# Shifted-window transformer block: layer norms, biased window attention, residuals and MLP

A Trainium2 kernel in raw Bass, and a series of changes to it. Each change is traced through the code, then its result is given.

`swin_block` gives each engine its own instruction stream, and explicit semaphores are the only order between the streams. A unit is 16 windows of 49 tokens; `rounds` walks the units with stages offset by up to seven iterations, and each iteration has eight sub-steps `k`, one for each pair of windows. The sync engine loads tokens and spreads high and low fp16 parts of queries and keys into the double-buffered `qp` and `kp`, the tensor engine computes scores in both orientations into `S` and `ST`, and the vector engine takes row maxima from `S`. GpSimd multiplies those maxima into `nmd`, a matmul adds them to `ST`, the scalar engine takes the exponential, and `times_v` multiplies by values held in the four-deep ring `vx`. The four PSUM banks of `M` are shared in turn by the projections, the transposes and the MLP, with a wait on the previous reader in front of each new use.

## The inputs

The reference program's inputs, by name, type and shape:

~~~text
x: float32 [32, 56, 56, 64]
L0_conv_norm1_w: float32 [64]
L0_conv_norm1_b: float32 [64]
L0_conv_qkv_w: float32 [192, 64]
L0_conv_proj_w: float32 [64, 64]
L0_conv_proj_b: float32 [64]
L0_conv_cpb_w1: float32 [128, 2]
L0_conv_cpb_b1: float32 [128]
L0_conv_cpb_w2: float32 [8, 128]
L0_conv_h_times: float32 []
L0_conv_pow_para: float32 []
L0_conv_ws_scalar: float32 []
L0_conv_ws_scalar2: float32 []
L0_conv_norm2_w: float32 [64]
L0_conv_norm2_b: float32 [64]
L0_conv_fc1_w: float32 [256, 64]
L0_conv_fc1_b: float32 [256]
L0_conv_fc2_w: float32 [64, 256]
L0_conv_fc2_b: float32 [64]
~~~

## The kernel

This version passes the check below.

~~~python
from contextlib import ExitStack
import numpy as np
import concourse.bass as bass
from concourse import mybir
F32 = mybir.dt.float32
F16 = mybir.dt.float16
ACT = mybir.ActivationFunctionType
ALU = mybir.AluOpType
AX_X = mybir.AxisListType.X
WIN = 7
N = WIN * WIN
SHIFT = 3
HEADS = 8
D = 8
C = HEADS * D
HID = 4 * C
PAIRS = 4
W0 = 64
R = W0 + N
RM = R + 8
T = PAIRS * 2 * N
UP = 2 * PAIRS
UT = 2 * T
HT = UT // 2
HK = HEADS * N
SPAN = 2 * WIN - 1
KEYS = N - 1
BIAS = 2 * KEYS
HALF = KEYS // 2
VC = 2 * D + 2
EPS = 1e-5
U = 8
NVEC = 23 + SPAN
NWT = 896
RING = 4
LAG = 4
FIRST = 7
def swin_block(nc, x, c_vec, c_weights, c_projb, c_keys, c_diag, c_shift, out):
    NSB = x.shape[0]
    ctx = ExitStack()
    with ctx:
        def sb(name, shape, dt=F32):
            return ctx.enter_context(nc.sbuf_tensor(name, shape, dt))
        def ps(name, shape):
            return ctx.enter_context(nc.psum_tensor(name, shape, F32))
        def sem(name):
            return ctx.enter_context(nc.semaphore(name))
        vec = sb("vec", [128, NVEC])
        weights = sb("weights", [128, NWT])
        diag = sb("diag", [RM, 2 * 4, N], F16)
        shiftw = sb("shiftw", [RM, 4, 3, N], F16)
        projb = sb("projb", [R, C])
        n1w, n1b, n2w, n2b, fc2b, lopart, cpbb1 = (vec[:, n:n + 1] for n in range(7))
        b1 = vec[:, 7:9]
        cpbw1 = vec[:, 9:11]
        cpbw2 = vec[:, 11:11 + HEADS]
        scal = vec[:, 19:23]
        line = vec[:, 23:23 + SPAN]
        ident = weights[:, 0:128]
        wqk = weights[:, 128:256]
        wproj = weights[:, 256:384]
        w1 = weights[:, 384:640]
        wv = weights[:, 640:768].rearrange("c (e f) -> c e f", e=2)
        w2 = weights[:, 768:896].rearrange("k (a c) -> k a c", a=2)
        st = sb("st", [128, 12, 4])
        tab = sb("tab", [128, 8, SPAN])
        sides = sb("sides", [128, 2, SPAN])
        hidden = sb("hidden", [128, SPAN, SPAN])
        first = sb("first", [W0 + HEADS, N])
        heads = sb("heads", [W0 + HEADS, HALF, N])
        mhalf = sb("mhalf", [R, UP])
        bias_t = sb("bias_t", [BIAS, HEADS, N])
        bias_hi = sb("bias_hi", [BIAS, HEADS, N], F16)
        bias_rows = sb("bias_rows", [BIAS, HEADS, N], F16)
        xin = [sb(f"xin{r}", [R, UP, C]) for r in range(RING)]
        xres = [sb(f"xres{r}", [R, UP, C]) for r in range(RING)]
        sum1 = sb("sum1", [R, UP])
        y0 = sb("y0", [R, UP, C])
        sq1 = sb("sq1", [R, UP, C])
        ss1 = sb("ss1", [R, UP])
        veps1 = sb("veps1", [R, UP])
        rstd1 = sb("rstd1", [R, UP])
        y1 = sb("y1", [R, UP, C])
        yT = sb("yT", [2 * C, UT // 2])
        hl = sb("hl", [128, 2, 2, 2, T // 2], F16)
        qp = [[sb(f"qp{n}{b}", [128, HEADS, T], F16) for b in range(2)] for n in range(2)]
        kp = [[sb(f"kp{n}{b}", [128, HEADS, T], F16) for b in range(2)] for n in range(2)]
        vx = [sb(f"vx{r}", [R, 16, 4, VC]) for r in range(RING)]
        nm = [sb(f"nm{n}", [RM, 2 * 4], F16) for n in range(LAG)]
        nmd = [sb(f"nmd{n}", [RM, 2 * 4, N], F16) for n in range(LAG)]
        pT = [sb(f"pT{n}", [R, 2, 4, N]) for n in range(LAG)]
        rec = sb("rec", [R, 4 * PAIRS, 2])
        on = sb("on", [R, UP, C])
        oT = sb("oT", [2 * C, 4, R])
        sum2 = sb("sum2", [R, UP])
        z0 = sb("z0", [R, UP, C])
        sq2 = sb("sq2", [R, UP, C])
        ss2 = sb("ss2", [R, UP])
        veps2 = sb("veps2", [R, UP])
        rstd2 = sb("rstd2", [R, UP])
        z1 = sb("z1", [R, UP, C])
        zT = sb("zT", [2 * C, UT // 2])
        gl = sb("gl", [128, 2, 2, UT // 2])
        mT = sb("mT", [2 * C, UP, W0])
        res = [sb(f"res{r}", [R, UP * C]) for r in range(2)]
        spread = nc.dram_tensor("spread", [HEADS, KEYS, N], F32, kind="Internal").ap()
        S = ps("S", [128, 512])
        ST = ps("ST", [128, 2, 512])
        O = ps("O", [128, 512])
        M = ps("M", [128, 4, 512])
        c_vec_in = sem("c_vec_in")
        c_weights_in = sem("c_weights_in")
        c_const_in = sem("c_const_in")
        c_keys_in = [[sem(f"c_keys_in{n}{b}") for b in range(2)] for n in range(2)]
        c_zero = sem("c_zero")
        c_blank = sem("c_blank")
        c_values = sem("c_values")
        c_chain = sem("c_chain")
        c_scaled = sem("c_scaled")
        c_act = sem("c_act")
        c_pool = sem("c_pool")
        c_tb = sem("c_tb")
        c_heads = sem("c_heads")
        c_spread = sem("c_spread")
        c_rows_in = sem("c_rows_in")
        c_bias = sem("c_bias")
        c_q = [[sem(f"c_q{n}{b}") for b in range(2)] for n in range(2)]
        s_x = [sem(f"s_x{r}") for r in range(RING)]
        s_sum1 = sem("s_sum1")
        s_y0 = sem("s_y0")
        s_sq1 = sem("s_sq1")
        s_ss1 = sem("s_ss1")
        s_ve1 = sem("s_ve1")
        s_rs1 = sem("s_rs1")
        s_y1 = sem("s_y1")
        s_xres = sem("s_xres")
        s_yTp = sem("s_yTp")
        s_yT = sem("s_yT")
        s_qk = sem("s_qk")
        s_hi = sem("s_hi")
        s_lo = sem("s_lo")
        s_q = [[sem(f"s_q{n}{b}") for b in range(2)] for n in range(2)]
        s_vp = sem("s_vp")
        s_vx = sem("s_vx")
        s_sc = sem("s_sc")
        s_nm = sem("s_nm")
        s_nmd = sem("s_nmd")
        s_sh = sem("s_sh")
        s_e = sem("s_e")
        s_pv = sem("s_pv")
        s_rec = sem("s_rec")
        s_on = sem("s_on")
        s_oTp = sem("s_oTp")
        s_oT = sem("s_oT")
        s_pj = sem("s_pj")
        s_att = sem("s_att")
        s_sum2 = sem("s_sum2")
        s_z0 = sem("s_z0")
        s_sq2 = sem("s_sq2")
        s_ss2 = sem("s_ss2")
        s_ve2 = sem("s_ve2")
        s_rs2 = sem("s_rs2")
        s_z1 = sem("s_z1")
        s_zTp = sem("s_zTp")
        s_zT = sem("s_zT")
        s_f = sem("s_f")
        s_g = sem("s_g")
        s_m = sem("s_m")
        s_mT = sem("s_mT")
        s_mo = sem("s_mo")
        s_res = sem("s_res")
        s_out = [sem(f"s_out{r}") for r in range(2)]
        ZEROED = RING + 2
        BLANK = 4
        VALUES = 3 * RING
        C_EXP, C_BASE, C_HID = 2, 10, 19
        def on_chip(u):
            return not isinstance(u, int) or 0 <= u < NSB
        def later(u, k=1):
            return not isinstance(u, int) or u >= k
        def rounds(eng, body):
            for i in range(-3, FIRST):
                body(i, i % 4)
            last = FIRST + 4 * ((NSB - 3 - FIRST) // 4)
            with eng.Fori(FIRST, last - 3, 4) as i:
                for t in range(4):
                    body(i + t, (FIRST + t) % 4)
            for i in range(last, NSB + 4):
                body(i, i % 4)
        def at_unit(i, k, back):
            return i + (k - back) // U, (k - back) % U
        def loaded(u, r):
            return 8 * u + 32 - 8 * (r % RING)
        block = ctx.enter_context(nc.Block())
        @block.sync
        def _(sp):
            sp.dma_start(vec[:], c_vec).then_inc(c_vec_in, 16)
            def held(value):
                return value if isinstance(value, int) else sp.snap(value)
            def load(u, r):
                src, used = [x[u, w] for w in range(2)], held(u - RING + 1)
                if later(u, RING):
                    sp.wait_ge(s_xres, used)
                else:
                    sp.wait_ge(c_zero, u + 1)
                for w in range(2):
                    sp.dma_start(xin[r % RING][W0 * w:W0 * w + N], src[w]).then_inc(s_x[r % RING], 16)
            def store(u, r):
                dst, made = [out[u, w] for w in range(2)], held(u + 1)
                sp.wait_ge(s_res, made)
                for w in range(2):
                    sp.dma_start(dst[w], res[r % 2][W0 * w:W0 * w + N].rearrange("n (a c) -> n a c", c=C)
                                 ).then_inc(s_out[r % 2], 16)
            def load_weights():
                sp.dma_start(weights[:], c_weights).then_inc(c_weights_in, 16)
            def load_constants():
                for dst, src in ((diag, c_diag), (shiftw, c_shift), (projb, c_projb)):
                    sp.dma_start(dst[:], src).then_inc(c_const_in, 16)
            def load_keys(n):
                for b in range(2):
                    sp.dma_start(kp[n][b][0:BIAS], c_keys).then_inc(c_keys_in[n][b], 16)
            def spread_bias():
                sp.wait_ge(c_heads, 3)
                for half in range(2):
                    sp.dma_start(spread[:, HALF * half:HALF * half + HALF], heads[W0 * half:W0 * half + HEADS]
                                 ).then_inc(c_spread, 16)
                sp.wait_ge(c_spread, 32)
                for half in range(2):
                    sp.dma_start(bias_t[KEYS * half:KEYS * half + KEYS], spread.rearrange("h k q -> k h q")
                                 ).then_inc(c_rows_in, 16)
            def spread_parts(u, r, b):
                if b == 0:
                    made, read = held(u + 1), held(U * u - U)
                    sp.wait_ge(s_lo, made)
                    if later(u, 2):
                        sp.wait_ge(s_sh, read)
                q, k = qp[r % 2][b], kp[r % 2][b]
                for qk, dst, order in ((0, q, (0, 1, 0, 1)), (1, k, (0, 1, 1, 0))):
                    for n, s in enumerate(order):
                        part = hl[C * qk:C * qk + C, s, b].rearrange("m a t -> m (a t)")
                        sp.dma_start(dst[BIAS + D * n:BIAS + D * n + D], part).then_inc(s_q[r % 2][b], 16)
            def body(i, m):
                a, n, g = i + 1, i + 3, i - 4
                if on_chip(n):
                    load(n, m + 3)
                if isinstance(i, int) and i == -3:
                    load_weights()
                if isinstance(i, int) and i == -2:
                    load_constants()
                    load_keys(0)
                    spread_bias()
                if on_chip(g):
                    store(g, m)
                if on_chip(a):
                    spread_parts(a, m + 1, 0)
                    spread_parts(a, m + 1, 1)
                if isinstance(i, int) and i == -1:
                    load_keys(1)
            rounds(sp, body)
            for r in range(2):
                sp.wait_ge(s_out[r], 16 * NSB)
        @block.gpsimd
        def _(pool):
            for r in range(RING):
                nc.gpsimd.memset(xin[r][:], 0.0).then_inc(c_zero, 1)
            nc.gpsimd.memset(mhalf[:], -0.5).then_inc(c_zero, 1)
            nc.gpsimd.memset(mT[:], 0.0).then_inc(c_zero, 1)
            def power_of_distance():
                pool.wait_ge(c_chain, C_BASE)
                nc.gpsimd.tensor_tensor(tab[:, 3, :], tab[:, 2, :], tab[:, 7, :], ALU.pow).then_inc(c_pool, 1)
            def blank_values(r):
                nc.gpsimd.memset(vx[r][:], 0.0).then_inc(c_values, 1)
                pool.wait_ge(c_values, 3 * r + 1)
                nc.gpsimd.memset(vx[r][0:N, :, :, 2 * D:2 * D + 1], 1.0).then_inc(c_values, 1)
                nc.gpsimd.memset(vx[r][W0:W0 + N, :, :, 2 * D + 1:2 * D + 2], 1.0).then_inc(c_values, 1)
                pool.wait_ge(c_values, 3 * r + 3)
            pool.wait_ge(c_zero, ZEROED)
            blank_values(0)
            blank_values(1)
            power_of_distance()
            def shift_rows(u, j):
                g = U * u + j
                pool.wait_ge(s_nm, g + 1)
                if later(u) or j >= LAG:
                    pool.wait_ge(s_sh, g + 1 - LAG)
                nc.gpsimd.tensor_tensor(nmd[j % LAG][:], diag[:], nm[j % LAG][:].unsqueeze(2).broadcast_to([RM, 2 * 4, N]),
                                        ALU.mult).then_inc(s_nmd, 1)
            def ln1_rstd(u):
                pool.wait_ge(s_ve1, u + 1)
                if later(u):
                    pool.wait_ge(s_y1, u)
                nc.gpsimd.tensor_tensor(rstd1[:], veps1[:], mhalf[:], ALU.pow).then_inc(s_rs1, 1)
            def ln1_rows(u):
                pool.wait_ge(s_rs1, u + 1)
                if later(u):
                    pool.wait_ge(s_yTp, u)
                nc.gpsimd.tensor_tensor(y1[:], y0[:], rstd1[:].unsqueeze(2).broadcast_to([R, UP, C]),
                                        ALU.mult).then_inc(s_y1, 1)
            def keep_residual(u, r):
                pool.wait_ge(s_x[r % RING], loaded(u, r))
                if later(u, RING):
                    pool.wait_ge(s_res, u - RING + 1)
                nc.gpsimd.tensor_tensor(xres[r % RING][:], xin[r % RING][:], projb[:].unsqueeze(1).broadcast_to([R, UP, C]),
                                        ALU.add).then_inc(s_xres, 1)
            def ln2_rstd(u):
                pool.wait_ge(s_ve2, u + 1)
                if later(u):
                    pool.wait_ge(s_z1, u)
                nc.gpsimd.tensor_tensor(rstd2[:], veps2[:], mhalf[:], ALU.pow).then_inc(s_rs2, 1)
            def ln2_rows(u):
                pool.wait_ge(s_rs2, u + 1)
                if later(u):
                    pool.wait_ge(s_zTp, u)
                nc.gpsimd.tensor_tensor(z1[:], z0[:], rstd2[:].unsqueeze(2).broadcast_to([R, UP, C]),
                                        ALU.mult).then_inc(s_z1, 1)
            def body(i, m):
                f, n, d = i + 2, i + 3, i - 2
                if isinstance(i, int) and i == 0:
                    blank_values(2)
                    blank_values(3)
                    pool.wait_ge(c_const_in, 48)
                for k in range(U):
                    if k == 0 and on_chip(i):
                        keep_residual(i, m)
                    if on_chip(i):
                        shift_rows(i, k)
                    if k == 1 and on_chip(f):
                        ln1_rows(f)
                    if k == 4 and on_chip(d):
                        ln2_rstd(d)
                        ln2_rows(d)
                    if k == 7 and on_chip(n):
                        ln1_rstd(n)
            rounds(pool, body)
        @block.scalar
        def _(act):
            act.wait_ge(c_vec_in, 16)
            act.wait_ge(c_chain, C_EXP)
            nc.scalar.activation(st[:, 1, :], st[:, 0, :], ACT.Exp, scale=-1.0).then_inc(c_act, 1)
            act.wait_ge(c_act, 1)
            nc.scalar.activation(st[:, 2, 0:3], st[:, 1, 0:3], ACT.Ln, bias=1.0).then_inc(c_act, 1)
            def place_bias(n, b):
                act.wait_ge(c_bias, 1)
                nc.scalar.activation(qp[n][b][0:BIAS].rearrange("p h (w q) -> p h w q", q=N),
                                     bias_rows[:].unsqueeze(2).broadcast_to([BIAS, HEADS, 8, N]), ACT.Copy).then_inc(c_q[n][b], 1)
            def square1(u):
                act.wait_ge(s_y0, u + 1)
                if later(u):
                    act.wait_ge(s_ss1, u)
                nc.scalar.activation(sq1[:], y0[:], ACT.Square).then_inc(s_sq1, 1)
            def high_parts(u, r):
                act.wait_ge(s_qk, u + 1)
                if later(u):
                    for b in range(2):
                        act.wait_ge(s_q[(r + 1) % 2][b], 64 * u + 64 - 64 * ((r + 1) % 2))
                nc.scalar.activation(hl[:, 0].rearrange("m b a t -> m a b t"),
                                     M[:, 0:2, 0:HT].rearrange("m a (b t) -> m a b t", b=2), ACT.Copy).then_inc(s_hi, 1)
            def place_v(u, r):
                act.wait_ge(s_vp, u + 1)
                if not later(u, RING):
                    act.wait_ge(c_values, 3 * u + 3)
                dst = vx[r % RING][:].rearrange("n s h f -> n (s h) f")
                for e in range(2):
                    rows = slice(W0 * e, W0 * e + N)
                    nc.scalar.activation(dst[rows, :, D * e:D * e + D],
                                         M[rows, 2, :].rearrange("n (s d) -> n s d", d=D),
                                         ACT.Copy).then_inc(s_vx, 1)
            def exp(u, j):
                g = U * u + j
                act.wait_ge(s_sh, g + 1)
                if later(u) or j >= LAG:
                    act.wait_ge(s_pv, g + 1 - LAG)
                nc.scalar.activation(pT[j % LAG][:].rearrange("k w h q -> k (w h q)"), ST[0:R, j % 2, 0:HK],
                                     ACT.Exp).then_inc(s_e, 1)
            def evac_oT(u):
                act.wait_ge(s_oTp, u + 1)
                if later(u):
                    act.wait_ge(s_pj, u)
                nc.scalar.activation(oT[:], M[:, 3, :].rearrange("c (p r) -> c p r", p=4)[:, :, 0:R], ACT.Copy).then_inc(s_oT, 1)
            def square2(u):
                act.wait_ge(s_z0, u + 1)
                if later(u):
                    act.wait_ge(s_ss2, u)
                nc.scalar.activation(sq2[:], z0[:], ACT.Square).then_inc(s_sq2, 1)
            def gelu(u, c):
                act.wait_ge(s_f, 2 * u + 1 + c)
                if c == 0 and later(u):
                    act.wait_ge(s_m, u)
                nc.scalar.activation(gl[:, c], M[:, 2 * c:2 * c + 2, 0:HT], ACT.Gelu,
                                     bias=b1[:, c:c + 1]).then_inc(s_g, 1)
            def evac_m(u):
                act.wait_ge(s_m, u + 1)
                if later(u):
                    act.wait_ge(s_mo, u)
                nc.scalar.activation(mT[:, :, 0:N], M[:, 2, 0:HT].rearrange("c (w n) -> c w n", n=N),
                                     ACT.Identity, bias=fc2b[:, 0:1]).then_inc(s_mT, 1)
            def body(i, m):
                a, n, c, d, e = i + 1, i + 3, i - 1, i - 2, i - 3
                if isinstance(i, int) and i == 0:
                    place_bias(0, 1)
                    act.wait_ge(c_zero, ZEROED)
                for k in range(U):
                    if isinstance(i, int) and i == 0 and k in (5, 7):
                        place_bias(1, k // 7)
                    if k == 0 and on_chip(a):
                        high_parts(a, m + 1)
                    if k == 1 and on_chip(a):
                        place_v(a, m + 1)
                    u, j = at_unit(i, k, 2)
                    if on_chip(u):
                        exp(u, j)
                    if k == 0 and on_chip(d):
                        square2(d)
                    if k == 2 and on_chip(e):
                        gelu(e, 0)
                        gelu(e, 1)
                    if k == 3 and on_chip(n):
                        square1(n)
                    if k == 4 and on_chip(c):
                        evac_oT(c)
                    if k == 5 and on_chip(e):
                        evac_m(e)
            rounds(act, body)
        @block.vector
        def _(dve):
            steps = [0]
            def then(ins):
                steps[0] += 1
                ins.then_inc(c_chain, 1)
                dve.wait_ge(c_chain, steps[0])
            V = nc.vector
            V.memset(S[:], -1.0).then_inc(c_blank, 1)
            V.memset(ST[:], 0.0).then_inc(c_blank, 1)
            V.memset(O[:], 1.0).then_inc(c_blank, 1)
            V.memset(M[:], 0.0).then_inc(c_blank, 1)
            dve.wait_ge(c_vec_in, 16)
            then(V.scalar_tensor_tensor(st[:, 0, 0:3], scal[:, 0:3], -1.0, scal[:, 0:3], ALU.mult, ALU.max))
            then(V.tensor_scalar(st[:, 0, 3:4], scal[:, 3:4], 1.0, None, ALU.mult))
            then(V.tensor_scalar(st[:, 3, 0:3], scal[:, 0:3], 0.0, None, ALU.max))
            dve.wait_ge(c_act, 1)
            then(V.tensor_scalar(st[:, 4, 0:1], st[:, 1, 3:4], 1.0, None, ALU.add))
            then(V.reciprocal(st[:, 5, 0:1], st[:, 4, 0:1]))
            then(V.tensor_scalar(tab[:, 7, :], line, 0.0, st[:, 5, 0:1], ALU.mult, ALU.add))
            dve.wait_ge(c_act, 2)
            then(V.tensor_tensor(st[:, 6, 0:3], st[:, 3, 0:3], st[:, 2, 0:3], ALU.add))
            then(V.tensor_scalar(tab[:, 0, :], line, st[:, 6, 0:1], None, ALU.mult))
            then(V.scalar_tensor_tensor(tab[:, 1, :], tab[:, 0, :], -1.0, tab[:, 0, :], ALU.mult, ALU.max))
            then(V.tensor_scalar(tab[:, 2, :], tab[:, 1, :], st[:, 6, 1:2], 1e-6, ALU.mult, ALU.add))
            then(V.reciprocal(st[:, 7, 0:1], st[:, 6, 2:3]))
            then(V.tensor_scalar(tab[:, 4, :], tab[:, 0, :], 0.0, None, ALU.is_lt))
            then(V.tensor_scalar(tab[:, 5, :], tab[:, 0, :], 0.0, None, ALU.is_gt))
            then(V.tensor_tensor(tab[:, 6, :], tab[:, 5, :], tab[:, 4, :], ALU.subtract))
            dve.wait_ge(c_pool, 1)
            then(V.scalar_tensor_tensor(tab[:, 1, :], tab[:, 3, :], st[:, 7, 0:1], tab[:, 6, :], ALU.mult, ALU.mult))
            then(V.tensor_scalar(sides[:, 0, :], tab[:, 1, :], cpbw1[:, 0:1], None, ALU.mult))
            then(V.tensor_scalar(sides[:, 1, :], tab[:, 1, :], cpbw1[:, 1:2], cpbb1, ALU.mult, ALU.add))
            then(V.tensor_tensor(hidden[:], sides[:, 0, :].unsqueeze(2).broadcast_to([128, SPAN, SPAN]),
                                 sides[:, 1, :].unsqueeze(1).broadcast_to([128, SPAN, SPAN]), ALU.add))
            then(V.tensor_scalar(hidden[:], hidden[:], 0.0, None, ALU.max))
            dve.wait_ge(c_weights_in, 16)
            V.tensor_scalar(wqk[:, 0:C], wqk[:, 0:C], float(D) ** -0.5, None, ALU.mult).then_inc(c_scaled, 1)
            def gather_heads():
                dve.wait_ge(c_tb, 1)
                then(V.tensor_copy(first[:], S[0:W0 + HEADS, 0:N]))
                for src, lo, hi in ((S[0:W0 + HEADS, N:10 * N], 0, 9), (ST[0:W0 + HEADS, 0, 0:10 * N], 9, 19),
                                    (ST[0:W0 + HEADS, 1, 0:5 * N], 19, 24)):
                    part = V.tensor_tensor(heads[:, lo:hi, :], src.rearrange("h (k q) -> h k q", q=N),
                                           first[:].unsqueeze(1).broadcast_to([W0 + HEADS, hi - lo, N]), ALU.subtract)
                    part.then_inc(c_heads, 1)
            def place_bias(n, b):
                dve.wait_ge(c_rows_in, 32)
                then(V.tensor_copy(bias_hi[:], bias_t[:]))
                V.scalar_tensor_tensor(bias_rows[:], bias_hi[:], lopart[0:BIAS], bias_t[:], ALU.mult, ALU.add).then_inc(c_bias, 1)
                dve.wait_ge(c_bias, 1)
                V.tensor_copy(qp[n][b][0:BIAS].rearrange("p h (w q) -> p h w q", q=N),
                              bias_rows[:].unsqueeze(2).broadcast_to([BIAS, HEADS, 8, N])).then_inc(c_q[n][b], 1)
            def ln1_sum(u, r):
                dve.wait_ge(s_x[r % RING], loaded(u, r))
                V.tensor_reduce(sum1[:], xin[r % RING][:], AX_X, ALU.add).then_inc(s_sum1, 1)
            def ln1_center(u, r):
                dve.wait_ge(s_sum1, u + 1)
                if later(u):
                    dve.wait_ge(s_y1, u)
                    dve.wait_ge(s_sq1, u)
                V.scalar_tensor_tensor(y0[:], sum1[:].unsqueeze(2).broadcast_to([R, UP, C]), -1.0 / C, xin[r % RING][:],
                                       ALU.mult, ALU.add).then_inc(s_y0, 1)
            def ln1_var(u):
                dve.wait_ge(s_sq1, u + 1)
                V.tensor_reduce(ss1[:], sq1[:], AX_X, ALU.add).then_inc(s_ss1, 1)
                dve.wait_ge(s_ss1, u + 1)
                if later(u):
                    dve.wait_ge(s_rs1, u)
                V.tensor_scalar(veps1[:], ss1[:], 1.0 / C, EPS, ALU.mult, ALU.add).then_inc(s_ve1, 1)
            def evac_yT(u):
                dve.wait_ge(s_yTp, u + 1)
                if later(u):
                    dve.wait_ge(s_vp, u)
                V.tensor_scalar(yT[:].rearrange("c (p w n) -> c p w n", p=4, w=2),
                                M[:, 1, :].rearrange("c (p w n) -> c p w n", w=2, n=W0)[:, :, :, 0:N], n1w[:, 0:1], n1b[:, 0:1], ALU.mult, ALU.add).then_inc(s_yT, 1)
            def low_parts(u):
                dve.wait_ge(s_hi, u + 1)
                V.tensor_tensor(hl[:, 1].rearrange("m b a t -> m a b t"),
                                M[:, 0:2, 0:HT].rearrange("m a (b t) -> m a b t", b=2),
                                hl[:, 0].rearrange("m b a t -> m a b t"), ALU.subtract).then_inc(s_lo, 1)
            def neg_max(u, j):
                g = U * u + j
                dve.wait_ge(s_sc, g + 1)
                if later(u) or j >= LAG:
                    dve.wait_ge(s_nmd, g + 1 - LAG)
                V.tensor_reduce(nm[j % LAG][:], S[0:RM, 0:HK].rearrange("q (h n) -> q h n", n=N),
                                AX_X, ALU.max, negate=True).then_inc(s_nm, 1)
            def normalise(u, b):
                dve.wait_ge(s_pv, U * u + 4 * b + 4)
                o = O[0:R, 0:PAIRS * 4 * VC].rearrange("r (a f) -> r a f", f=VC)
                V.reciprocal(rec[:], o[:, :, 2 * D:VC]).then_inc(s_rec, 1)
                dve.wait_ge(s_rec, 2 * u + b + 1)
                if b == 0 and later(u):
                    dve.wait_ge(s_oTp, u)
                V.tensor_tensor(on[:, PAIRS * b:PAIRS * b + PAIRS, :].rearrange("r p (h e d) -> r (p h) e d", e=2, d=D),
                                o[:, :, 0:2 * D].rearrange("r a (e d) -> r a e d", d=D),
                                rec[:].unsqueeze(3).broadcast_to([R, 4 * PAIRS, 2, D]), ALU.mult).then_inc(s_on, 1)
            def add_attention(u, r):
                dve.wait_ge(s_pj, u + 1)
                dve.wait_ge(s_xres, u + 1)
                held = xres[r % RING][:].rearrange("r (p h) c -> r p h c", h=2)
                V.tensor_tensor(held, M[0:R, 0, :].rearrange("r (p h c) -> r p h c", h=2, c=C), held,
                                ALU.add).then_inc(s_att, 1)
            def ln2_sum(u, r):
                dve.wait_ge(s_att, u + 1)
                V.tensor_reduce(sum2[:], xres[r % RING][:], AX_X, ALU.add).then_inc(s_sum2, 1)
            def ln2_center(u, r):
                dve.wait_ge(s_sum2, u + 1)
                if later(u):
                    dve.wait_ge(s_z1, u)
                    dve.wait_ge(s_sq2, u)
                V.scalar_tensor_tensor(z0[:], sum2[:].unsqueeze(2).broadcast_to([R, UP, C]), -1.0 / C, xres[r % RING][:],
                                       ALU.mult, ALU.add).then_inc(s_z0, 1)
            def ln2_var(u):
                dve.wait_ge(s_sq2, u + 1)
                V.tensor_reduce(ss2[:], sq2[:], AX_X, ALU.add).then_inc(s_ss2, 1)
                dve.wait_ge(s_ss2, u + 1)
                if later(u):
                    dve.wait_ge(s_rs2, u)
                V.tensor_scalar(veps2[:], ss2[:], 1.0 / C, EPS, ALU.mult, ALU.add).then_inc(s_ve2, 1)
            def evac_zT(u):
                dve.wait_ge(s_zTp, u + 1)
                if later(u):
                    dve.wait_ge(s_f, 2 * u)
                V.tensor_scalar(zT[:].rearrange("c (p w n) -> c p w n", p=4, w=2),
                                M[:, 2, :].rearrange("c (p w n) -> c p w n", w=2, n=W0)[:, :, :, 0:N], n2w[:, 0:1], n2b[:, 0:1], ALU.mult, ALU.add).then_inc(s_zT, 1)
            def result(u, r):
                dve.wait_ge(s_mo, u + 1)
                if later(u, 2):
                    dve.wait_ge(s_out[r % 2], 16 * u - 16 * (r % 2))
                V.tensor_tensor(res[r % 2][:], M[0:R, 3, :], xres[r % RING][:].rearrange("r p c -> r (p c)"),
                                ALU.add).then_inc(s_res, 1)
            def body(i, m):
                a, f, n, c, d, e, g = i + 1, i + 2, i + 3, i - 1, i - 2, i - 3, i - 4
                if isinstance(i, int) and i == -2:
                    gather_heads()
                if isinstance(i, int) and i == 0:
                    place_bias(0, 0)
                for k in range(U):
                    if k == 0:
                        if on_chip(d):
                            ln2_sum(d, m + 2)
                        if on_chip(e):
                            evac_zT(e)
                        if on_chip(c):
                            normalise(c, 0)
                    if k == 4 and on_chip(c):
                        normalise(c, 1)
                    if on_chip(i):
                        neg_max(i, k)
                    if k == 0:
                        if on_chip(g):
                            result(g, m)
                        if on_chip(d):
                            ln2_center(d, m + 2)
                    if k == 1:
                        if on_chip(a):
                            low_parts(a)
                        if on_chip(d):
                            ln2_var(d)
                    if k == 2 and on_chip(n):
                        ln1_sum(n, m + 3)
                    if k == 3 and on_chip(n):
                        ln1_center(n, m + 3)
                    if k == 4 and on_chip(f):
                        evac_yT(f)
                    if k == 5 and on_chip(n):
                        ln1_var(n)
                    if k == 6 and on_chip(c):
                        add_attention(c, m + 3)
            rounds(dve, body)
        @block.tensor
        def _(pe):
            MM = nc.tensor.matmul
            pe.wait_ge(c_vec_in, 16)
            pe.wait_ge(c_blank, BLANK)
            pe.wait_ge(c_chain, C_HID)
            for n in range(HALF + 1):
                for half in range(2):
                    kr, kc = divmod(HALF * half + n if n else 0, WIN)
                    dst = S[:] if n < 10 else ST[:, n // 10 - 1, :]
                    mm = MM(dst[W0 * half:W0 * half + HEADS, N * (n % 10):N * (n % 10) + N], cpbw2,
                            hidden[:, kr:kr + WIN, kc:kc + WIN], start=True, stop=True, tile_position=(0, W0 * half))
            mm.then_inc(c_tb, 1)
            def span(j):
                return T // 2 * (j % 2) + 2 * N * ((j % 4) // 2)
            def variant(r, j):
                return 2 * (r % 4 == 3 and j >= 4) + (j % 4 == 3)
            def scores(u, r, j):
                b = j // 4
                if later(u) or j >= 1:
                    pe.wait_ge(s_nm, U * u + j)
                if j % 4 == 0:
                    pe.wait_ge(s_q[r % 2][b], 128 * (u // 2) + 128)
                    if not later(u, 2):
                        pe.wait_ge(c_q[u % 2][b], 1)
                        pe.wait_ge(c_keys_in[u % 2][b], 16)
                q, key, v = qp[r % 2][b], kp[r % 2][b], variant(r, j)
                for w in range(2):
                    t = slice(span(j) + N * w, span(j) + N * w + N)
                    for hp in range(4):
                        for e in range(2):
                            mm = MM(S[W0 * e:W0 * e + N, N * (4 * w + hp):N * (4 * w + hp + 1)], q[:, 2 * hp + e, t],
                                    key[:, 2 * hp + e, t], start=(w == 0 and hp == 0), stop=(v == 0), skip_group_check=True)
                first = 0 if v >= 2 else 4
                for e in range(2 if v else 0):
                    mm = MM(S[W0 * e:W0 * e + N, N * first:HK], shiftw[:, v, 2, :],
                            diag[:, first:8, :].rearrange("r h n -> r (h n)"), start=False, stop=True, skip_group_check=True)
                mm.then_inc(s_sc, 1)
            def scores_T(u, r, j):
                q, key = qp[r % 2][j // 4], kp[r % 2][j // 4]
                if later(u) or j >= 2:
                    pe.wait_ge(s_e, U * u + j - 1)
                for w in range(2):
                    t = slice(span(j) + N * w, span(j) + N * w + N)
                    for hp in range(4):
                        for e in range(2):
                            MM(ST[W0 * e:W0 * e + N, j % 2, N * (4 * w + hp):N * (4 * w + hp + 1)], key[:, 2 * hp + e, t],
                               q[:, 2 * hp + e, t], start=(w == 0 and hp == 0), stop=False, skip_group_check=True)
            def shift(u, r, j):
                pe.wait_ge(s_nmd, U * u + j + 1)
                for e in range(2):
                    mm = MM(ST[W0 * e:W0 * e + N, j % 2, 0:HK], shiftw[:, variant(r, j), e, :],
                            nmd[j % LAG][:].rearrange("r h n -> r (h n)"), start=False, stop=True, skip_group_check=True)
                mm.then_inc(s_sh, 1)
            def times_v(u, r, j):
                p = j % 4
                pe.wait_ge(s_e, U * u + j + 1)
                if j == 0:
                    pe.wait_ge(s_vx, 2 * u + 2)
                if p == 0 and (later(u) or j == 4):
                    pe.wait_ge(s_on, 2 * u + j // 4)
                window = 8 * (j // 4) + 4 * ((j % 4) // 2) + j % 2
                for hp in range(4):
                    for w in range(2):
                        mm = MM(O[W0 * w:W0 * w + N, (4 * p + hp) * VC:(4 * p + hp + 1) * VC],
                                pT[j % LAG][:, w, hp, :], vx[r % RING][:, window + 2 * w, hp, :],
                                start=True, stop=True, tile_position=(0, W0 * w))
                mm.then_inc(s_pv, 1)
            def turn_tokens(bank, src, sem_out):
                tokens = src[:].rearrange("r p c -> r (p c)")
                for q in range(4):
                    mm = nc.tensor.transpose(M[:, bank, 2 * W0 * q:2 * W0 * q + R], tokens[:, 2 * C * q:2 * C * q + 2 * C],
                                             ident[0:R, 0:R])
                mm.then_inc(sem_out, 1)
            def turn_y(u, e):
                pe.wait_ge(s_y1, u + 1)
                if on_chip(e):
                    pe.wait_ge(s_g, 2 * e + 1)
                elif later(u):
                    pe.wait_ge(s_lo, u)
                turn_tokens(1, y1, s_yTp)
            def project_qk(u, d):
                pe.wait_ge(s_yT, u + 1)
                if on_chip(d):
                    pe.wait_ge(s_att, d + 1)
                for h in range(2):
                    rows = slice(C * h, C * h + C)
                    mm = MM(M[:, h, 0:HT], wqk[rows, :], yT[rows, :], start=True, stop=True)
                mm.then_inc(s_qk, 1)
            def room_for_v(u, e, g):
                if on_chip(e):
                    pe.wait_ge(s_zT, e + 1)
                elif later(u):
                    pe.wait_ge(s_vx, 2 * u)
                if on_chip(g):
                    pe.wait_ge(s_res, g + 1)
            def project_v(u):
                for s in range(8):
                    for e in range(2):
                        mm = MM(M[W0 * e:W0 * e + N, 2, C * s:C * s + C], yT[:, N * s:N * s + N], wv[:, e, :],
                                start=True, stop=True, tile_position=(0, W0 * e))
                mm.then_inc(s_vp, 1)
            def turn_o(u, e, a):
                pe.wait_ge(s_on, 2 * u + 2)
                if not on_chip(e):
                    pe.wait_ge(s_vx, 2 * a + 2)
                turn_tokens(3, on, s_oTp)
            def project_out(u, f):
                pe.wait_ge(s_oT, u + 1)
                if on_chip(f):
                    pe.wait_ge(s_yT, f + 1)
                for q in range(4):
                    for w in range(2):
                        mm = MM(M[W0 * w:W0 * w + N, 0, 2 * C * q:2 * C * q + 2 * C], oT[:, q, W0 * w:W0 * w + N], wproj,
                                start=True, stop=True, tile_position=(0, W0 * w))
                mm.then_inc(s_pj, 1)
            def turn_z(u, e, a):
                pe.wait_ge(s_z1, u + 1)
                if on_chip(e):
                    pe.wait_ge(s_mT, e + 1)
                else:
                    pe.wait_ge(s_vx, 2 * a + 2)
                turn_tokens(2, z1, s_zTp)
            def fc1(u, c):
                for h in range(2):
                    rows = slice(C * h, C * h + C)
                    mm = MM(M[:, 2 * c + h, 0:HT], w1[rows, 128 * c:128 * c + 128], zT[rows, :], start=True, stop=True)
                mm.then_inc(s_f, 1)
            def fc1_low(u, a, d):
                pe.wait_ge(s_zT, u + 1)
                if on_chip(a):
                    pe.wait_ge(s_lo, a + 1)
                elif on_chip(d):
                    pe.wait_ge(s_att, d + 1)
                fc1(u, 0)
            def fc1_high(u, a, g):
                if on_chip(a):
                    pe.wait_ge(s_vx, 2 * a + 2)
                elif on_chip(g):
                    pe.wait_ge(s_res, g + 1)
                fc1(u, 1)
            def fc2(u):
                pe.wait_ge(s_g, 2 * u + 2)
                for c in range(2):
                    for h in range(2):
                        mm = MM(M[C * h:C * h + C, 2, 0:HT], w2[:, c, :], gl[:, c, h, :],
                                start=(c == 0), stop=(c == 1), tile_position=(0, C * h), skip_group_check=True)
                mm.then_inc(s_m, 1)
            def turn_back(u):
                pe.wait_ge(s_mT, u + 1)
                src = mT[:].rearrange("c w n -> c (w n)")
                for q in range(4):
                    mm = nc.tensor.transpose(M[0:R, 3, 2 * C * q:2 * C * q + 2 * C], src[:, 2 * W0 * q:2 * W0 * q + R],
                                             ident[:])
                mm.then_inc(s_mo, 1)
            def body(i, m):
                a, f, c, d, e, g = i + 1, i + 2, i - 1, i - 2, i - 3, i - 4
                if i == -2:
                    pe.wait_ge(c_weights_in, 16)
                    pe.wait_ge(c_scaled, 1)
                if i == 0:
                    pe.wait_ge(c_const_in, 48)
                for k in range(U):
                    u2, j2 = at_unit(i, k, 2)
                    r2 = m if k >= 2 else m + 3
                    u4, j4 = at_unit(i, k, 4)
                    r4 = m if k >= 4 else m + 3
                    if k == 0 and on_chip(g):
                        turn_back(g)
                    if on_chip(i):
                        scores(i, m, k)
                    if k == 1 and on_chip(a):
                        room_for_v(a, e, g)
                    if on_chip(u2):
                        scores_T(u2, r2, j2)
                    if k == 0 and on_chip(a):
                        project_qk(a, d)
                    if k == 1 and on_chip(a):
                        project_v(a)
                    if k == 2 and on_chip(e):
                        fc1_low(e, a, d)
                    if k == 3 and on_chip(e):
                        fc1_high(e, a, g)
                    if k == 4 and on_chip(f):
                        turn_y(f, e)
                    if k == 5 and on_chip(c):
                        turn_o(c, e, a)
                    if k == 6 and on_chip(c):
                        project_out(c, f)
                    if k == 7 and on_chip(d):
                        turn_z(d, e, a)
                    if on_chip(u2):
                        shift(u2, r2, j2)
                    if on_chip(u4):
                        times_v(u4, r4, j4)
                    if k == 4 and on_chip(e):
                        fc2(e)
            for i in range(-3, NSB + 4):
                body(i, i % 4)
def shape_constants():
    ident = np.eye(128, dtype=np.float32)
    co = np.stack(np.meshgrid(np.arange(WIN), np.arange(WIN), indexing="ij")).reshape(2, -1)
    keys = np.zeros((BIAS, HEADS, 8, N), np.float16)
    lopart = np.zeros((128, 1), np.float32)
    lopart[KEYS:BIAS] = -1.0
    for row in range(BIAS):
        keys[row, :, :, N - 2 - row % KEYS] = 1.0
    part = np.where(np.arange(WIN) < WIN - SHIFT, 0, 1)
    prow, pcol = part[co[0]], part[co[1]]
    diag = np.zeros((RM, 2, 4, N), np.float16)
    shiftw = np.zeros((RM, 4, 3, N), np.float16)
    for e in range(2):
        diag[W0 * e:W0 * e + N] = np.eye(N)[:, None, None, :]
        shiftw[W0 * e:W0 * e + N, :, e] = 1.0
    for w in range(2):
        for r in range(2):
            for c in range(2):
                row = 4 * w + 2 * r + c
                for first, factor in ((N, 24992.0), (R, 8.0)):
                    diag[first + row] = 0.0
                    diag[first + row, w] = np.where((prow == r) & (pcol == c), -40000.0, 0.0)
                    for v in range(4):
                        unseen = ((prow != r) & bool(v // 2)) | ((pcol != c) & bool(v % 2 and w == 1))
                        shiftw[first + row, v, :] = np.where(unseen, factor, 0.0)
    line = (np.arange(-(WIN - 1), WIN, dtype=np.float32) / np.float32(WIN - 1)).astype(np.float32)
    return ident, keys.reshape(BIAS, HEADS, 8 * N), lopart, diag.reshape(RM, 8, N), shiftw, line
def kernel(x, L0_conv_norm1_w, L0_conv_norm1_b, L0_conv_qkv_w, L0_conv_proj_w, L0_conv_proj_b, L0_conv_cpb_w1,
           L0_conv_cpb_b1, L0_conv_cpb_w2, L0_conv_h_times, L0_conv_pow_para, L0_conv_ws_scalar, L0_conv_ws_scalar2,
           L0_conv_norm2_w, L0_conv_norm2_b, L0_conv_fc1_w, L0_conv_fc1_b, L0_conv_fc2_w, L0_conv_fc2_b):
    import concourse.bacc as bacc
    from concourse.bass_utils import run_bass_kernel_spmd
    B, H, W, _ = x.shape
    nh, nw = H // WIN, W // WIN
    def rows(a):
        return np.broadcast_to(np.asarray(a).reshape(1, -1), (R, np.asarray(a).size))
    xs = np.roll(np.asarray(x), (-SHIFT, -SHIFT), axis=(1, 2))
    xs = xs.reshape(B, nh, WIN, PAIRS, 2, WIN, C).transpose(0, 1, 4, 2, 5, 3, 6).reshape(B * nh // 2, 2, 2, N, PAIRS, C)
    xs = xs.transpose(0, 2, 3, 1, 4, 5).reshape(B * nh // 2, 2, N, UP, C)
    ident, keys, lopart, diag, shiftw, line = shape_constants()
    def twice(a):
        a = np.asarray(a)
        return np.tile(a.reshape(C, a.size // C), (2, 1))
    def apart(a):
        a = np.asarray(a).reshape(C, -1, a.shape[-1])
        both = np.zeros((2, C, a.shape[1], 2, a.shape[2]), np.float32)
        both[0, :, :, 0], both[1, :, :, 1] = a, a
        return both.reshape(2 * C, -1)
    def every(*a):
        return np.broadcast_to(np.concatenate([np.asarray(v).reshape(-1) for v in a]), (128, sum(np.asarray(v).size for v in a)))
    qkv = np.asarray(L0_conv_qkv_w).reshape(3, HEADS, D, C)
    fc2_wT = np.asarray(L0_conv_fc2_w).T.reshape(2, 128, C).transpose(1, 0, 2)
    vectors = [twice(L0_conv_norm1_w), twice(L0_conv_norm1_b), twice(L0_conv_norm2_w), twice(L0_conv_norm2_b),
               twice(L0_conv_fc2_b), lopart, np.asarray(L0_conv_cpb_b1).reshape(128, 1),
               np.asarray(L0_conv_fc1_b).reshape(2, 128).T, np.asarray(L0_conv_cpb_w1), np.asarray(L0_conv_cpb_w2).T,
               every(L0_conv_h_times, L0_conv_ws_scalar, L0_conv_ws_scalar2, L0_conv_pow_para), every(line)]
    matrices = [ident, twice(qkv[0:2].transpose(3, 0, 2, 1)), apart(np.asarray(L0_conv_proj_w).T),
                twice(np.asarray(L0_conv_fc1_w).T),
                apart(qkv[2].reshape(4, 2, D, C).transpose(3, 1, 0, 2).reshape(C, 2, C // 2)),
                fc2_wT.reshape(128, 2 * C)]
    ins = {
        "x": xs, "c_vec": np.concatenate(vectors, axis=1), "c_weights": np.concatenate(matrices, axis=1),
        "c_projb": rows(L0_conv_proj_b), "c_keys": keys, "c_diag": diag, "c_shift": shiftw,
    }
    nc = bacc.Bacc("TRN2", target_bir_lowering=False, num_devices=1)
    arrays, aps = {}, {}
    for name, a in ins.items():
        a = np.ascontiguousarray(a)
        arrays["in_" + name] = a
        aps[name] = nc.dram_tensor("in_" + name, a.shape, mybir.dt.from_np(a.dtype), kind="ExternalInput").ap()
    out = nc.dram_tensor("out", xs.shape, F32, kind="ExternalOutput").ap()
    swin_block(nc, out=out, **aps)
    r = run_bass_kernel_spmd(nc, [arrays], core_ids=[0])
    got = r.results[0]["out"]
    got = got.reshape(B * nh // 2, 2, N, 2, PAIRS, C).transpose(0, 3, 1, 2, 4, 5)
    got = got.reshape(B, nh, 2, WIN, WIN, PAIRS, C).transpose(0, 1, 3, 5, 2, 4, 6).reshape(B, H, W, C)
    return np.roll(got, (SHIFT, SHIFT), axis=(1, 2))
~~~

## The check

Each version is built for the chip and then run in the instruction-level simulator with its race detector on. The run must end, and the outputs must be finite and agree with the reference within bounds. A version can fail by a data race (a PSUM bank conflict among them), a semaphore race, a deadlock, NaN or inf, wrong values, a read of memory that it has not written, or a refusal by the build. The simulator fills memory that was never written with NaN and refuses most reads of bytes that still belong to an earlier tile.

## Change 1, to the kernel above

~~~diff
--- before.py
+++ after.py
@@ -615,7 +615,7 @@
                 if later(u) or j >= 1:
                     pe.wait_ge(s_nm, U * u + j)
                 if j % 4 == 0:
-                    pe.wait_ge(s_q[r % 2][b], 128 * (u // 2) + 128)
+                    pe.wait_ge(s_q[r % 2][b], 80 * (u // 2) + 80)
                     if not later(u, 2):
                         pe.wait_ge(c_q[u % 2][b], 1)
                         pe.wait_ge(c_keys_in[u % 2][b], 16)
~~~

The change lowers the value that `scores` waits for on `s_q[r % 2][b]` from 128 to 80 per use of a buffer pair. Two things are to be checked: whether 80 is the full sum of the increments that `spread_parts` attaches to `s_q[r % 2][b]` for one unit, and whether all rows of `qp` and `kp` that `scores` and `scores_T` read have landed when that wait is met.

`spread_parts` loops over two tensors and, with `for n, s in enumerate(order)`, over four parts. One unit therefore issues eight transfers for each `b`, every one ending in `.then_inc(s_q[r % 2][b], 16)`, which is 8 x 16 = 128 per use of a pair. With `u // 2` at 0 the new wait asks for 80, the worth of five transfers.

`scores` and `scores_T` contract over all 128 partitions of `q` and `key`: 96 `BIAS` rows and four groups of 8. In issue order the first five transfers fill the four groups of `qp` and rows 96 to 103 of `kp`, so rows 104 to 127 of `kp` belong to the last three. The count does not even single out those five. Sync puts no wait between the eight, and the Trainium skill (DMA: Bandwidth & Descriptors) states that transfers in flight on one semaphore fill each other's count. On `s_q[0][0]`, transfers 4 to 8 reach 80 as well as 1 to 5, so the wait orders no particular row before the matmuls.

Verdict: it fails with a semaphore race.

Result: the version failed with a semaphore race.

~~~text
SemaphoreRace: PE (I-3697) waits for semaphore $140 s_q00 >= 80, which can be met by SP (I-75) (incremented it to 16), SP (I-76) (incremented it to 32), SP (I-77) (incremented it to 48), SP (I-78) (incremented it to 64), SP (I-79) (incremented it to 80) and also by SP (I-78) (incremented it to 64), SP (I-79) (incremented it to 80), SP (I-80) (incremented it to 96), SP (I-81) (incremented it to 112), SP (I-82) (incremented it to 128): on hardware the wait may pass after either.
~~~

## Change 2, to the kernel above

~~~diff
--- before.py
+++ after.py
@@ -103,6 +103,7 @@
         gl = sb("gl", [128, 2, 2, UT // 2])
         mT = sb("mT", [2 * C, UP, W0])
         res = [sb(f"res{r}", [R, UP * C]) for r in range(2)]
+        parts = nc.dram_tensor("parts", [RING, 2, 2, 2, D, HEADS, T], F16, kind="Internal").ap()
         spread = nc.dram_tensor("spread", [HEADS, KEYS, N], F32, kind="Internal").ap()
         S = ps("S", [128, 512])
         ST = ps("ST", [128, 2, 512])
@@ -139,6 +140,7 @@
         s_qk = sem("s_qk")
         s_hi = sem("s_hi")
         s_lo = sem("s_lo")
+        s_parts = [sem(f"s_parts{b}") for b in range(2)]
         s_q = [[sem(f"s_q{n}{b}") for b in range(2)] for n in range(2)]
         s_vp = sem("s_vp")
         s_vx = sem("s_vx")
@@ -171,7 +173,7 @@
         s_res = sem("s_res")
         s_out = [sem(f"s_out{r}") for r in range(2)]
         ZEROED = RING + 2
-        BLANK = 4
+        BLANK = 3
         VALUES = 3 * RING
         C_EXP, C_BASE, C_HID = 2, 10, 19
         def on_chip(u):
@@ -211,6 +213,12 @@
                 for w in range(2):
                     sp.dma_start(dst[w], res[r % 2][W0 * w:W0 * w + N].rearrange("n (a c) -> n a c", c=C)
                                  ).then_inc(s_out[r % 2], 16)
+            def write_parts(u, r):
+                sp.wait_ge(s_lo, u + 1)
+                for b in range(2):
+                    for qk in range(2):
+                        sp.dma_start(parts[r % RING, b, qk].rearrange("s d h t -> (d h) s t"),
+                                     hl[C * qk:C * qk + C, :, b].rearrange("m s a t -> m s (a t)")).then_inc(s_parts[b], 16)
             def load_weights():
                 sp.dma_start(weights[:], c_weights).then_inc(c_weights_in, 16)
             def load_constants():
@@ -228,17 +236,17 @@
                 for half in range(2):
                     sp.dma_start(bias_t[KEYS * half:KEYS * half + KEYS], spread.rearrange("h k q -> k h q")
                                  ).then_inc(c_rows_in, 16)
-            def spread_parts(u, r, b):
-                if b == 0:
-                    made, read = held(u + 1), held(U * u - U)
-                    sp.wait_ge(s_lo, made)
-                    if later(u, 2):
-                        sp.wait_ge(s_sh, read)
-                q, k = qp[r % 2][b], kp[r % 2][b]
-                for qk, dst, order in ((0, q, (0, 1, 0, 1)), (1, k, (0, 1, 1, 0))):
-                    for n, s in enumerate(order):
-                        part = hl[C * qk:C * qk + C, s, b].rearrange("m a t -> m (a t)")
-                        sp.dma_start(dst[BIAS + D * n:BIAS + D * n + D], part).then_inc(s_q[r % 2][b], 16)
+            def read_parts(u, r, b):
+                if b == 0 and later(u, 2):
+                    sp.wait_ge(s_sh, U * u - U)
+                sp.wait_ge(s_parts[b], 32 * u + 32)
+                q, k, landed = qp[r % 2][b], kp[r % 2][b], s_q[r % 2][b]
+                both = [parts[r % RING, b, qk].rearrange("s d h t -> (s d) h t") for qk in range(2)]
+                sp.dma_start(q[BIAS:BIAS + 2 * D], both[0]).then_inc(landed, 16)
+                sp.dma_start(k[BIAS:BIAS + 2 * D], both[1]).then_inc(landed, 16)
+                sp.dma_start(q[BIAS + 2 * D:BIAS + 4 * D], both[0]).then_inc(landed, 16)
+                sp.dma_start(k[BIAS + 2 * D:BIAS + 3 * D], parts[r % RING, b, 1, 1]).then_inc(landed, 16)
+                sp.dma_start(k[BIAS + 3 * D:BIAS + 4 * D], parts[r % RING, b, 1, 0]).then_inc(landed, 16)
             def body(i, m):
                 a, n, g = i + 1, i + 3, i - 4
                 if on_chip(n):
@@ -252,8 +260,9 @@
                 if on_chip(g):
                     store(g, m)
                 if on_chip(a):
-                    spread_parts(a, m + 1, 0)
-                    spread_parts(a, m + 1, 1)
+                    write_parts(a, m + 1)
+                    read_parts(a, m + 1, 0)
+                    read_parts(a, m + 1, 1)
                 if isinstance(i, int) and i == -1:
                     load_keys(1)
             rounds(sp, body)
@@ -348,11 +357,11 @@
                 if later(u):
                     act.wait_ge(s_ss1, u)
                 nc.scalar.activation(sq1[:], y0[:], ACT.Square).then_inc(s_sq1, 1)
-            def high_parts(u, r):
+            def high_parts(u):
                 act.wait_ge(s_qk, u + 1)
                 if later(u):
                     for b in range(2):
-                        act.wait_ge(s_q[(r + 1) % 2][b], 64 * u + 64 - 64 * ((r + 1) % 2))
+                        act.wait_ge(s_parts[b], 32 * u)
                 nc.scalar.activation(hl[:, 0].rearrange("m b a t -> m a b t"),
                                      M[:, 0:2, 0:HT].rearrange("m a (b t) -> m a b t", b=2), ACT.Copy).then_inc(s_hi, 1)
             def place_v(u, r):
@@ -403,7 +412,7 @@
                     if isinstance(i, int) and i == 0 and k in (5, 7):
                         place_bias(1, k // 7)
                     if k == 0 and on_chip(a):
-                        high_parts(a, m + 1)
+                        high_parts(a)
                     if k == 1 and on_chip(a):
                         place_v(a, m + 1)
                     u, j = at_unit(i, k, 2)
@@ -615,7 +624,7 @@
                 if later(u) or j >= 1:
                     pe.wait_ge(s_nm, U * u + j)
                 if j % 4 == 0:
-                    pe.wait_ge(s_q[r % 2][b], 128 * (u // 2) + 128)
+                    pe.wait_ge(s_q[r % 2][b], 80 * (u // 2) + 80)
                     if not later(u, 2):
                         pe.wait_ge(c_q[u % 2][b], 1)
                         pe.wait_ge(c_keys_in[u % 2][b], 16)
~~~

The change routes the parts of `hl` through a DRAM ring `parts`, using `write_parts` and `read_parts`, and changes the waits on `s_q`, `s_parts` and `c_blank`. Two things are to be checked: whether the waits on `s_parts` and `s_q` cover every transfer into and out of `parts`, and whether the memset of `M` is ordered before the first matmul into `M` when `BLANK` is 3.

`write_parts` adds 2 x 16 = 32 to each `s_parts[b]` per unit, and `read_parts` waits for `32 * u + 32` before its five loads. Those add 80 to `s_q`, and `80 * (u // 2) + 80` is every increment of the pair's `u // 2 + 1` uses. `high_parts` waits for `32 * u` on both semaphores, so the copies out of `hl` through unit u - 1 are complete. A slot of `parts` was last read for unit u - 4. Before writing unit u, sync passed `sp.wait_ge(s_sh, U * u - U)` for unit u - 1, which covers the shifts through unit u - 3, each behind `scores` waits on its own loads.

The memset of `M` is the fourth increment of `c_blank`. The Trainium skill (PSUM — Partial Sum Buffer) states that VectorE's queue is strict FIFO and that attached increments fire on completion. The 19 chained instructions follow that memset, and the tensor engine waits on `pe.wait_ge(c_chain, C_HID)`, 19, before its first matmul. `turn_y` of unit 0, the first writer of `M`, comes later still.

Verdict: it passes the check.

Result: the version passed the check.

## Change 3, on top of change 2

~~~diff
--- before.py
+++ after.py
@@ -173,7 +173,7 @@
         s_res = sem("s_res")
         s_out = [sem(f"s_out{r}") for r in range(2)]
         ZEROED = RING + 2
-        BLANK = 3
+        BLANK = 4
         VALUES = 3 * RING
         C_EXP, C_BASE, C_HID = 2, 10, 19
         def on_chip(u):
@@ -667,7 +667,7 @@
                 for hp in range(4):
                     for w in range(2):
                         mm = MM(O[W0 * w:W0 * w + N, (4 * p + hp) * VC:(4 * p + hp + 1) * VC],
-                                pT[j % LAG][:, w, hp, :], vx[r % RING][:, window + 2 * w, hp, :],
+                                pT[j % LAG][:, w, hp, :], vx[r % RING][:, window + w, hp, :],
                                 start=True, stop=True, tile_position=(0, W0 * w))
                 mm.then_inc(s_pv, 1)
             def turn_tokens(bank, src, sem_out):
~~~

The change sets `BLANK` to 4 and makes `times_v` index `vx` with `window + w` in place of `window + 2 * w`. Two things are to be checked: whether slot `window + w` of `vx`, as `project_v` and `place_v` fill it, holds the values of the window that `pT[j % LAG][:, w]` describes, and whether `c_blank` reaches 4 before any wait that depends on the tensor engine.

`project_v` puts token block `s` at columns `C * s` of bank 2. Block s = 2q + w is row window w, and `apart` splits its 64 columns into halves of 32 by window parity par. `place_v` lays 64 groups of 8 into `(s h)`, four to a slot, so window (q, w, par) fills slot 2s + par = 4q + 2w + par.

In `times_v`, `8 * (j // 4) + 4 * ((j % 4) // 2) + j % 2` is 4q + par, and `pT[j % LAG][:, w]` is row window w because `scores_T` offsets its tokens by `N * w`. For w = 0 the index is right. For w = 1 it is 4q + par + 1: j = 0 reads slot 1, which holds w = 0 of j = 1, while its own values are in slot 2; j = 1 reads slot 2 while its own are in slot 3.

The four memsets stand ahead of the vector engine's first wait, so `c_blank` reaches 4 unaided. The kernel runs to its end, with every w = 1 window weighting another window's values.

Verdict: it gives wrong values.

Result: the version gave wrong values.

~~~text
output 0 (32, 56, 56, 64): relative error 7.059e-01 (under 2e-2 is asked for); farthest at (26, 54, 15, 55): 15.828490257263184 for -6.088753700256348
~~~

## Change 4, on top of change 2

~~~diff
--- before.py
+++ after.py
@@ -173,7 +173,7 @@
         s_res = sem("s_res")
         s_out = [sem(f"s_out{r}") for r in range(2)]
         ZEROED = RING + 2
-        BLANK = 3
+        BLANK = 4
         VALUES = 3 * RING
         C_EXP, C_BASE, C_HID = 2, 10, 19
         def on_chip(u):
@@ -371,8 +371,8 @@
                 dst = vx[r % RING][:].rearrange("n s h f -> n (s h) f")
                 for e in range(2):
                     rows = slice(W0 * e, W0 * e + N)
-                    nc.scalar.activation(dst[rows, :, D * e:D * e + D],
-                                         M[rows, 2, :].rearrange("n (s d) -> n s d", d=D),
+                    nc.scalar.activation(dst[rows, :, D * e:D * e + D].rearrange("n (a s) d -> n a s d", a=2),
+                                         M[rows, 2, :].rearrange("n (s a m d) -> n a s m d", a=2, m=4, d=D),
                                          ACT.Copy).then_inc(s_vx, 1)
             def exp(u, j):
                 g = U * u + j
~~~

The change sets `BLANK` to 4 and makes `place_v` copy `M` into `vx` through rearranged views that put axis `a` outermost in the free dimensions. Two things are to be checked: whether the slot that `times_v` computes as `window + 2 * w` is the one that `place_v` fills for that window, and whether the two views passed to `nc.scalar.activation` have shapes that the instruction accepts.

`times_v` reads slot `window + 2 * w`, which is 4q + 2w + par for q = 2(j // 4) + (j % 4) // 2 and par = j % 2. `project_v` leaves eight blocks s = 2q + w in bank 2, each ordered as par (2), head pair (4), d (8). The new source view `"n (s a m d) -> n a s m d"` walks par, its axis `a`, outermost, while the destination view `"n (a s) d -> n a s d"` walks the 64 groups of `vx` straight through. Group 32a + 4s + m receives (a, s, m), and four groups make a slot, so the window lands in slot 8par + 2q + w.

The two slot numbers agree only where 7par = 2q + w, that is for slots 0 and 15. For j = 1 and w = 0, slot 1 is read, but it holds j = 0 with w = 1.

The views have shapes [49, 2, 8, 4, 8] and [49, 2, 32, 8], 512 elements per partition each. The source's `m` and `d` form one run of 32, which leaves three free dimensions. The copy is legal, and 14 of 16 windows get foreign values.

Verdict: it gives wrong values.

Result: the version gave wrong values.

~~~text
output 0 (32, 56, 56, 64): relative error 9.366e-01 (under 2e-2 is asked for); farthest at (9, 3, 53, 55): 11.107197761535645 for -9.616146087646484
~~~

## Change 5, on top of change 2

~~~diff
--- before.py
+++ after.py
@@ -31,7 +31,7 @@
 EPS = 1e-5
 U = 8
 NVEC = 23 + SPAN
-NWT = 896
+NWT = 768
 RING = 4
 LAG = 4
 FIRST = 7
@@ -58,10 +58,10 @@
         line = vec[:, 23:23 + SPAN]
         ident = weights[:, 0:128]
         wqk = weights[:, 128:256]
-        wproj = weights[:, 256:384]
-        w1 = weights[:, 384:640]
-        wv = weights[:, 640:768].rearrange("c (e f) -> c e f", e=2)
-        w2 = weights[:, 768:896].rearrange("k (a c) -> k a c", a=2)
+        wproj = weights[:, 256:320]
+        w1 = weights[:, 320:576]
+        wv = weights[:, 576:640].rearrange("c (e f) -> c e f", e=2)
+        w2 = weights[:, 640:768].rearrange("k (a c) -> k a c", a=2)
         st = sb("st", [128, 12, 4])
         tab = sb("tab", [128, 8, SPAN])
         sides = sb("sides", [128, 2, SPAN])
@@ -371,8 +371,8 @@
                 dst = vx[r % RING][:].rearrange("n s h f -> n (s h) f")
                 for e in range(2):
                     rows = slice(W0 * e, W0 * e + N)
-                    nc.scalar.activation(dst[rows, :, D * e:D * e + D],
-                                         M[rows, 2, :].rearrange("n (s d) -> n s d", d=D),
+                    nc.scalar.activation(dst[rows, :, D * e:D * e + D].rearrange("n (a s) d -> n a s d", a=2),
+                                         M[rows, 2:4, 0:256].rearrange("n a (s d) -> n a s d", d=D),
                                          ACT.Copy).then_inc(s_vx, 1)
             def exp(u, j):
                 g = U * u + j
@@ -441,7 +441,6 @@
             V.memset(S[:], -1.0).then_inc(c_blank, 1)
             V.memset(ST[:], 0.0).then_inc(c_blank, 1)
             V.memset(O[:], 1.0).then_inc(c_blank, 1)
-            V.memset(M[:], 0.0).then_inc(c_blank, 1)
             dve.wait_ge(c_vec_in, 16)
             then(V.scalar_tensor_tensor(st[:, 0, 0:3], scal[:, 0:3], -1.0, scal[:, 0:3], ALU.mult, ALU.max))
             then(V.tensor_scalar(st[:, 0, 3:4], scal[:, 3:4], 1.0, None, ALU.mult))
@@ -532,7 +531,7 @@
                 dve.wait_ge(s_pj, u + 1)
                 dve.wait_ge(s_xres, u + 1)
                 held = xres[r % RING][:].rearrange("r (p h) c -> r p h c", h=2)
-                V.tensor_tensor(held, M[0:R, 0, :].rearrange("r (p h c) -> r p h c", h=2, c=C), held,
+                V.tensor_tensor(held, M[0:R, 0:2, 0:4 * C].rearrange("r h (p c) -> r p h c", c=C), held,
                                 ALU.add).then_inc(s_att, 1)
             def ln2_sum(u, r):
                 dve.wait_ge(s_att, u + 1)
@@ -663,11 +662,11 @@
                     pe.wait_ge(s_vx, 2 * u + 2)
                 if p == 0 and (later(u) or j == 4):
                     pe.wait_ge(s_on, 2 * u + j // 4)
-                window = 8 * (j // 4) + 4 * ((j % 4) // 2) + j % 2
+                window = 8 * (j % 2) + 4 * (j // 4) + 2 * ((j % 4) // 2)
                 for hp in range(4):
                     for w in range(2):
                         mm = MM(O[W0 * w:W0 * w + N, (4 * p + hp) * VC:(4 * p + hp + 1) * VC],
-                                pT[j % LAG][:, w, hp, :], vx[r % RING][:, window + 2 * w, hp, :],
+                                pT[j % LAG][:, w, hp, :], vx[r % RING][:, window + w, hp, :],
                                 start=True, stop=True, tile_position=(0, W0 * w))
                 mm.then_inc(s_pv, 1)
             def turn_tokens(bank, src, sem_out):
@@ -700,9 +699,11 @@
                     pe.wait_ge(s_res, g + 1)
             def project_v(u):
                 for s in range(8):
-                    for e in range(2):
-                        mm = MM(M[W0 * e:W0 * e + N, 2, C * s:C * s + C], yT[:, N * s:N * s + N], wv[:, e, :],
-                                start=True, stop=True, tile_position=(0, W0 * e))
+                    for h in range(2):
+                        for e in range(2):
+                            rows = slice(C * h, C * h + C)
+                            mm = MM(M[W0 * e:W0 * e + N, 2 + h, 32 * s:32 * s + 32], yT[rows, N * s:N * s + N],
+                                    wv[rows, e, :], start=True, stop=True, tile_position=(C * h, W0 * e))
                 mm.then_inc(s_vp, 1)
             def turn_o(u, e, a):
                 pe.wait_ge(s_on, 2 * u + 2)
@@ -714,9 +715,9 @@
                 if on_chip(f):
                     pe.wait_ge(s_yT, f + 1)
                 for q in range(4):
-                    for w in range(2):
-                        mm = MM(M[W0 * w:W0 * w + N, 0, 2 * C * q:2 * C * q + 2 * C], oT[:, q, W0 * w:W0 * w + N], wproj,
-                                start=True, stop=True, tile_position=(0, W0 * w))
+                    for h in range(2):
+                        rows = slice(C * h, C * h + C)
+                        mm = MM(M[0:R, h, C * q:C * q + C], oT[rows, q, :], wproj[rows, :], start=True, stop=True)
                 mm.then_inc(s_pj, 1)
             def turn_z(u, e, a):
                 pe.wait_ge(s_z1, u + 1)
@@ -844,11 +845,6 @@
     def twice(a):
         a = np.asarray(a)
         return np.tile(a.reshape(C, a.size // C), (2, 1))
-    def apart(a):
-        a = np.asarray(a).reshape(C, -1, a.shape[-1])
-        both = np.zeros((2, C, a.shape[1], 2, a.shape[2]), np.float32)
-        both[0, :, :, 0], both[1, :, :, 1] = a, a
-        return both.reshape(2 * C, -1)
     def every(*a):
         return np.broadcast_to(np.concatenate([np.asarray(v).reshape(-1) for v in a]), (128, sum(np.asarray(v).size for v in a)))
     qkv = np.asarray(L0_conv_qkv_w).reshape(3, HEADS, D, C)
@@ -857,9 +853,8 @@
                twice(L0_conv_fc2_b), lopart, np.asarray(L0_conv_cpb_b1).reshape(128, 1),
                np.asarray(L0_conv_fc1_b).reshape(2, 128).T, np.asarray(L0_conv_cpb_w1), np.asarray(L0_conv_cpb_w2).T,
                every(L0_conv_h_times, L0_conv_ws_scalar, L0_conv_ws_scalar2, L0_conv_pow_para), every(line)]
-    matrices = [ident, twice(qkv[0:2].transpose(3, 0, 2, 1)), apart(np.asarray(L0_conv_proj_w).T),
-                twice(np.asarray(L0_conv_fc1_w).T),
-                apart(qkv[2].reshape(4, 2, D, C).transpose(3, 1, 0, 2).reshape(C, 2, C // 2)),
+    matrices = [ident, twice(qkv[0:2].transpose(3, 0, 2, 1)), twice(np.asarray(L0_conv_proj_w).T),
+                twice(np.asarray(L0_conv_fc1_w).T), twice(qkv[2].reshape(4, 2, D, C).transpose(3, 1, 0, 2)),
                 fc2_wT.reshape(128, 2 * C)]
     ins = {
         "x": xs, "c_vec": np.concatenate(vectors, axis=1), "c_weights": np.concatenate(matrices, axis=1),
~~~

The change packs `wproj` and `wv` without zero blocks, splits `project_v` and `project_out` over two banks each, reorders `vx` slots, and drops the memset of `M`. Two things are to be checked: whether existing waits order the new writes to `M` banks 1 and 3 against those banks' other users, and whether `place_v` and `times_v` agree on each window's `vx` slot.

Bank 1 is used by `project_qk`, `fc1_low`, `turn_y` and now half of `project_out`. `project_out` already waits on `pe.wait_ge(s_yT, f + 1)`, after `evac_yT` has read the bank; at the tail, with `f` off the chip, `fc2` has waited for both `gelu` calls. The next `project_qk` waits for `s_att`, or `fc1_low` does once `a` is off the chip. Bank 3 goes `turn_back`, now `project_v`, `fc1_high`, `turn_o`. `room_for_v` waits on `pe.wait_ge(s_res, g + 1)`, and `fc1_high` on `pe.wait_ge(s_vx, 2 * a + 2)`; in early iterations `turn_o` makes that same `s_vx` wait, and where `g` is still off the chip `project_v` comes after the `s_oT` wait of any earlier `project_out`, so `evac_oT` has read the bank.

`project_v` puts block s = 2q + w of half h at bank `2 + h`, columns `32 * s`. `place_v` maps it to group 32h + 4s + m, hence slot 8h + 2q + w. `times_v` computes `8 * (j % 2) + 4 * (j // 4) + 2 * ((j % 4) // 2)` plus w, the same number.

Without the memset, `project_out` itself writes partitions 0 to 112, columns 0 to 255 of banks 0 and 1, which is exactly what `add_attention` reads.

Verdict: it passes the check.

Result: the version passed the check.
